# A change to a kernel

A Trainium2 kernel in raw Bass. Each change is traced through the code before it is run; then its result is given, and at the end why.

## The inputs

From the reference program:

~~~python
kernel_name = 'mk_seq_postln_d1_jaxref_r8_73e5c8'
~~~

The reference program's inputs, by name, type and shape:

~~~text
L0_attn_x: float32 [2, 1024, 256]
L0_attn_w_dkv: float32 [256, 64]
L0_attn_w_kr: float32 [256, 64]
L0_attn_w_uk: float32 [64, 2048]
L0_attn_w_uv: float32 [64, 2048]
L0_attn_w_dq: float32 [256, 192]
L0_attn_w_qr: float32 [192, 1024]
L0_attn_w_uq: float32 [192, 2048]
L0_attn_w_o: float32 [2048, 256]
L0_ffn_w1: float32 [682, 256]
L0_ffn_w3: float32 [682, 256]
L0_ffn_w2: float32 [256, 682]
~~~

## The kernel

This version passes the check below. Parts that the changes do not touch are left out, as marked.

~~~python
import math
from contextlib import ExitStack
import numpy as np
import concourse.bass as bass
from concourse import mybir
B, S, D = 2, 1024, 256
H, DR, DN, DV = 16, 64, 128, 128
KVR, QR = 64, 192
HID = 682
THETA = 10000.0
EPS = 1e-5
P = 128
QT = S // P
KT = S // P
KC = D // P
PAIRS = H // 2
HALF = S // 2
GROUPS = 4
HT = -(-HID // P)
LAST = HID - (HT - 1) * P
W = 3 * HT * D
PROB_UP = 2.0 ** 14
VAL_UP = 2.0 ** 8
TILES = 4 * 4
EXP0, PT0, LO0, PV0, OUT0, ROW0, Y0, STORED0 = 2, 4, 2, 1, 1, 1, 2, 1
def rope_tables():
    inv = np.float32(1.0) / np.float32(THETA) ** (np.arange(0, DR, 2, dtype=np.float32) / np.float32(DR))
    ang = np.arange(S, dtype=np.float32)[:, None] * inv[None, :].astype(np.float32)
    cos = np.cos(ang.astype(np.float64)).astype(np.float32).T
    sin = np.sin(ang.astype(np.float64)).astype(np.float32).T
    return np.ascontiguousarray(np.tile(cos, (4, 1))), np.ascontiguousarray(np.tile(sin, (4, 1)))
def build(nc, x, w_dkv, w_kr, w_uk, w_uv, w_dq, w_qr, w_uq, w_o, w1, w3, w2, cos, sin, out):
    F = mybir.dt.float32
    R = mybir.dt.float32r
    F16 = mybir.dt.float16
    I32 = mybir.dt.int32
    ALU = mybir.AluOpType
    ACT = mybir.ActivationFunctionType
    AX = mybir.AxisListType
    SCALE = 1.0 / math.sqrt(DR + DN)
    x_v = x.rearrange("b (t p) d -> b p t d", p=P)
    out_v = out.rearrange("b (t p) d -> b p t d", p=P)
    wo_v = w_o.rearrange("(h n) d -> n h d", n=DV)
    ternary = nc.dram_tensor("ternary", [P, W], F, kind="Internal").ap()
    ctx = ExitStack()
    with ctx:
        def sem(name):
            return ctx.enter_context(nc.semaphore(name))
        def sb(stack, name, shape, dt):
            return stack.enter_context(nc.sbuf_tensor(name, shape, dt))
# ... lines 51 to 53 left out
        def lay(start, *tensors):
            made, at = [], start
            for name, shape, dt in tensors:
                made.append(nc.alloc_sbuf_tensor_at(name, shape, dt, offset=base + at))
                at += -(-math.prod(shape[1:]) * (2 if dt == F16 else 4) // 64) * 64
            top[0] = max(top[0], at)
            return made, at
# ... lines 61 to 75 left out
        def rows_in(slot):
            return QO[:, slot:slot + 3:2, :].rearrange("p s (t d) -> p s t d", d=D)
        xr, res, x1, yo = rows_in(1), rows_in(5), rows_in(9), rows_in(13)
        def tok(rows, t):
            return rows[:, t // 4, t % 4, :]
        (Q_hi, Q_lo, probs), SHARED_AT = lay(
            HEAD_AT, ("Q_hi", [P, 2, S], R), ("Q_lo", [P, 2, S], R), ("probs", [P, 2, S], F))
        (TT,), _ = lay(HEAD_AT, ("TT", [P, W], R))
        (PT_hi, PT_lo), _ = lay(SHARED_AT, ("PT_hi", [P, 2, 2, KT, HALF], F16), ("PT_lo", [P, 2, 2, KT, HALF], F16))
        (xq, xT, tcos, tsin, wkv_raw, wkv, wdq, wdq_b), WORK_AT = lay(
            SHARED_AT, ("xq", [P, QT, D], F), ("xT", [P, KC, S], F), ("tcos", [P, S], F), ("tsin", [P, S], F),
            ("wkv_raw", [P, KC, P], F), ("wkv", [P, KC, P], F), ("wdq", [P, KC, QR], F),
            ("wdq_b", [P, KC, 2, QR - P], F))
# ... lines 89 to 91 left out
        (qmul,), _ = lay(MUL_AT, ("qmul", [P, 4, S], F))
        (Kf, kmul), _ = lay(MUL_AT, ("Kf", [P, S], F), ("kmul", [P, 2, S], F))
        (turned,), _ = lay(SHARED_AT, ("turned", [P, 2, S], F))
        (x1T_hi, x1T_lo, g_hi, g_lo), _ = lay(
            WORK_AT, ("x1T_hi", [P, KC, HALF], R), ("x1T_lo", [P, KC, HALF], R),
            ("g_hi", [P, HT, HALF], R), ("g_lo", [P, HT, HALF], R))
        act = QO[:, 0, :].rearrange("p (t q) -> p t q", t=2)
        gate = QO[:, 2, :].rearrange("p (t q) -> p t q", t=2)
        (wuq_a, wuq_b, wuk, wuv, wo, wqr), AT = lay(
            QO_AT, ("wuq_a", [P, H * DN], F), ("wuq_b", [QR - P, H * DN], F), ("wuk", [KVR, H * DN], F),
            ("wuv", [KVR, H * DV], F), ("wo", [P, H, D], F), ("wqr", [P, 2, H * DR], F))
        (ones, asum), AT = lay(AT, ("ones", [P, P], F), ("asum", [P, 4], F))
        assert AT <= HEAD_AT
        (tern,), AT = lay(HEAD_AT, ("tern", [P, W], R))
        (below,), AT = lay(AT, ("below", [P, HT * D], F))
        assert AT <= SHARED_AT
        (w13, w2n, wT), _ = lay(WORK_AT, ("w13", [P, 2, HT, D], F), ("w2n", [P, KC, HT * P], F), ("wT", [P, 2, 384], F))
        assert top[0] <= 4 * arena.shape[1], (top[0], 4 * arena.shape[1])
        Sa = ctx.enter_context(nc.psum_tensor("Sa", [P, S], F))
        Sb = ctx.enter_context(nc.psum_tensor("Sb", [P, S], F))
        Ta = ctx.enter_context(nc.psum_tensor("Ta", [P, HALF], F))
        Tb = ctx.enter_context(nc.psum_tensor("Tb", [P, HALF], F))
        Oa = ctx.enter_context(nc.psum_tensor("Oa", [P, HALF], F))
        Ob = ctx.enter_context(nc.psum_tensor("Ob", [P, HALF], F))
        SS, TS, OS = (Sa, Sb), (Ta, Tb), (Oa, Ob)
        SQ = (Sa[:, 0:HALF], Sa[:, HALF:S], Sb[:, 0:HALF], Sb[:, HALF:S])
        held = sem("held")
        const_ready = sem("const_ready")
        w_qk_in, w_o_in, w_qr_in, w_ff_in = sem("w_qk_in"), sem("w_o_in"), sem("w_qr_in"), sem("w_ff_in")
        pad_ready = sem("pad_ready")
        wt_ps, wt_sb = sem("wt_ps"), sem("wt_sb")
        prod_ps, prod_hi, prod_lo = sem("prod_ps"), sem("prod_hi"), sem("prod_lo")
        qr_hi, qr_lo = sem("qr_hi"), sem("qr_lo")
        ff_sum, ff_mean, ff_step = sem("ff_sum"), sem("ff_mean"), sem("ff_step")
        ff_tern, ff_ps, ff_sb, ff_out = sem("ff_tern"), sem("ff_ps"), sem("ff_sb"), sem("ff_out")
# ... lines 127 to 148 left out
        def hold(eng, s, value):
            eng.wait_ge(s, value)
            eng.sem_inc(held, 1)
        @block.sync
        def _(sp):
            sp.dma_start(wuq_a[:, :], w_uq[0:P, :]).then_inc(w_qk_in, 16)
            sp.dma_start(wuq_b[:, :], w_uq[P:QR, :]).then_inc(w_qk_in, 16)
            sp.dma_start(wuk[:, :], w_uk).then_inc(w_qk_in, 16)
            sp.dma_start(wuv[:, :], w_uv).then_inc(w_qk_in, 16)
            sp.dma_start(wo[:, :, :], wo_v).then_inc(w_o_in, 16)
            sp.wait_ge(pad_ready, 3)
            for i, w in enumerate((w1, w3)):
                sp.dma_start(w13[:, i, 0:HT - 1, :],
                             w[0:(HT - 1) * P, :].rearrange("(t p) d -> p t d", p=P)).then_inc(w_ff_in, 16)
                sp.dma_start(w13[0:LAST, i, HT - 1, :], w[(HT - 1) * P:HID, :]).then_inc(w_ff_in, 16)
            sp.dma_start(w2n[:, :, 0:HID], w2.rearrange("(t p) h -> p t h", p=P)).then_inc(w_ff_in, 16)
            sp.dma_start(wqr[:, 0, :], w_qr[0:P, :]).then_inc(w_qr_in, 16)
            sp.dma_start(wqr[0:64, 1, :], w_qr[P:QR, :]).then_inc(w_qr_in, 16)
            sp.dma_start(wqr[64:128, 1, :], w_qr[P:QR, :]).then_inc(w_qr_in, 16)
            with sp.Fori(0, B) as b:
                sp.wait_ge(pv_done, b * 2 * PAIRS + PV0)
                sp.dma_start(xq[:, :, :], x_v[b]).then_inc(proj_in, 16)
                for kc in range(KC):
                    sp.dma_start(wkv_raw[:, kc, 0:DR], w_kr[kc * P:(kc + 1) * P, :]).then_inc(proj_in, 16)
                    sp.dma_start(wkv_raw[:, kc, DR:P], w_dkv[kc * P:(kc + 1) * P, :]).then_inc(proj_in, 16)
                    sp.dma_start(wdq[:, kc, :], w_dq[kc * P:(kc + 1) * P, :]).then_inc(proj_in, 16)
                sp.dma_start(tcos[:, :], cos).then_inc(proj_in, 16)
                sp.dma_start(tsin[:, :], sin).then_inc(proj_in, 16)
                for g in range(GROUPS):
                    if g == 1:
                        hold(sp, y_ready, b * 2 + Y0)
                    if g == 3:
                        hold(sp, y_stored, b + STORED0)
                    for j in range(2):
                        sp.wait_ge(rope_sum, b * 2 * GROUPS + 2 * g + j + 1)
                        for s in range(4):
                            sp.dma_start(QO[32 * j:32 * j + 32, 4 * g + s, :],
                                         turned[32 * s:32 * s + 32, j, :]).then_inc(turned_out[j], 16)
                sp.wait_ge(q_split_lo, b * H + 4)
                for h in range(2):
                    sp.dma_start(xr[:, h, :, :], x_v[b][:, 4 * h:4 * h + 4, :]).then_inc(xr_in, 16)
                sp.wait_ge(ff_out, 16)
                sp.wait_ge(pt_ps, b * 2 * TILES * PAIRS + 2 * TILES * PAIRS + PT0)
                sp.dma_start(TT[:, :].bitcast(F), ternary).then_inc(tt_in, 16)
        @block.gpsimd
        def _(pool):
            nc.gpsimd.memset(ident[:, :], 0.0).then_inc(const_ready, 1)
            nc.gpsimd.memset(ones[:, :], 1.0).then_inc(const_ready, 1)
            nc.gpsimd.memset(minus_half[:, :], -0.5).then_inc(const_ready, 1)
            pool.wait_ge(const_ready, 3)
            nc.gpsimd.affine_select(out=ident[:, :], in_=ident[:, :], compare_op=ALU.not_equal, fill=1.0, base=0,
                                    pattern=[[-1, P]], channel_multiplier=1).then_inc(const_ready, 1)
            for i in range(2):
                nc.gpsimd.memset(w13[:, i, HT - 1, :], 0.0).then_inc(pad_ready, 1)
            nc.gpsimd.memset(w2n[:, :, HID:HT * P], 0.0).then_inc(pad_ready, 1)
            pool.sem_inc(y_stored, STORED0)
            with pool.Fori(0, B) as b:
                def split_low(tile, pair, a):
                    pool.wait_ge(q_split_hi, pair * 2 + a + 1)
                    nc.gpsimd.tensor_tensor(Q_lo[:, a, :], QO[:, tile, :], Q_hi[:, a, :].bitcast(F),
                                            ALU.subtract).then_inc(q_split_lo, 1)
                for g in range(GROUPS):
                    for j, op in enumerate((ALU.subtract, ALU.add)):
                        pool.wait_ge(rope_mul, b * 4 * GROUPS + 4 * g + j + 3)
                        if g >= 1:
                            pool.wait_ge(turned_out[j], b * 64 * GROUPS + 64 * g)
                        nc.gpsimd.tensor_tensor(turned[:, j, :], qmul[:, 2 * j, :], qmul[:, 2 * j + 1, :],
                                                op).then_inc(rope_sum, 1)
                    if g == 1:
                        for a in range(2):
                            split_low(a, b * PAIRS, a)
                def widen(group, h):
                    hold(pool, rden_ready, group + 1)
                    src = rden[:, h].rearrange("p a t -> p t a").unsqueeze(3).broadcast_to([P, 4, 2, KVR])
                    nc.gpsimd.tensor_scalar(rden_wide[:, :, :, :], src, 1.0, 1.0, ALU.mult,
                                            ALU.mult).then_inc(wide_ready, 1)
                def pair_pool(p, first, last):
                    pair = b * PAIRS + p
                    if not first:
                        widen(pair * 2 - 1, 1)
                    widen(pair * 2, 0)
                    if not last:
                        for a in range(2):
                            split_low(p * 2 + 2 + a, pair + 1, a)
                pair_pool(0, True, False)
                with pool.Fori(1, PAIRS - 1) as p:
                    pair_pool(p, False, False)
                pair_pool(PAIRS - 1, False, True)
                widen(b * PAIRS * 2 + 2 * PAIRS - 1, 1)
                def power(h, n):
                    pool.wait_ge(ln_step, n)
                    nc.gpsimd.tensor_tensor(rstd[:, 4 * h:4 * h + 4], ve[:, 4 * h:4 * h + 4], minus_half[:, :],
                                            ALU.pow).then_inc(ln_pow, 1)
                for h in range(2):
                    power(h, b * 4 + h + 1)
                for h in range(2):
                    for t in range(HT):
                        pool.wait_ge(ghi_done, b * 2 * HT + HT * h + t + 1)
                        nc.gpsimd.tensor_tensor(g_lo[:, t, :], gate[:, t % 2, :], g_hi[:, t, :].bitcast(F),
                                                ALU.subtract).then_inc(glo_done, 1)
                    power(h, b * 4 + 3 + h)
                    pool.wait_ge(y_ready, b * 2 + h + 1 + Y0)
                    nc.gpsimd.dma_start(out_v[b][:, 4 * h:4 * h + 4, :], yo[:, h, :, :]).then_inc(y_out, 16)
                pool.wait_ge(y_out, b * 32 + 32)
                pool.sem_inc(y_stored, 1)
        @block.scalar
        def _(act_):
            def copy(o, i, scale=1.0):
                return nc.scalar.activation(o, i, ACT.Copy, scale=scale)
            act_.sem_inc(exp_done, EXP0)
            act_.sem_inc(row_ready, ROW0)
            def weights_out(h):
                act_.wait_ge(wt_ps, h + 1)
                if h >= 2:
                    act_.wait_ge(prod_ps, h - 1)
                copy(wT[:, h % 2, :], TS[h % 2][:, 0:384]).then_inc(wt_sb, 1)
            def product_high(j):
                act_.wait_ge(prod_ps, 2 * j + 2)
                tile = 4 * (j // 2) + 2 + j % 2
                copy(Wq_hi[:, tile, :, :], OS[j % 2][:, 0:256].rearrange("p (c m) -> p c m", c=2)).then_inc(prod_hi, 1)
            weights_out(0)
            weights_out(1)
            for h in range(2, H):
                weights_out(h)
                if h % 2 == 0:
                    product_high(h // 2 - 1)
            product_high(PAIRS - 1)
            act_.wait_ge(w_qr_in, 48)
            for j in range(2):
                for c in range(2):
                    src = wqr[:, c, :].rearrange("p (g m two) -> p two g m", two=2, m=P)[:, j]
                    copy(Wq_hi[:, j::4, c, :], src).then_inc(qr_hi, 1)
            for n in range(9):
                act_.wait_ge(ff_ps, n + 1)
                copy(tern[:, n * HALF:(n + 1) * HALF], SQ[n % 4]).then_inc(ff_sb, 1)
            act_.wait_ge(ff_sb, 9)
            act_.dma_start(ternary, tern[:, :].bitcast(F)).then_inc(ff_out, 16)
            with act_.Fori(0, B) as b:
                for n in range(4):
                    act_.wait_ge(xT_ps, b * 4 + n + 1)
                    copy(xT[:, n % 2, n // 2 * HALF:(n // 2 + 1) * HALF], (Ta, Tb, Oa, Ob)[n][:, :]).then_inc(xT_sb, 1)
                act_.wait_ge(kv_ps, b + 1)
                copy(Kf[64:128, :], Sa[64:128, :]).then_inc(k_lat, 1)
                act_.wait_ge(cqa_ps, b + 1)
                copy(cq_hi[:, :], Sb[:, :], SCALE).then_inc(cq_hid, 1)
                act_.wait_ge(cqb_ps, b + 1)
                for n in range(2):
                    copy(cq_s[:, n * HALF:(n + 1) * HALF], TS[n][:, :], SCALE).then_inc(cq_hid, 1)
                act_.wait_ge(k_lat, b + 1)
                act_.wait_ge(k_step, b * 11 + 4)
                copy(K_hi[:, :], Kf[:, :]).then_inc(k_hi, 1)
                act_.wait_ge(v_ps, b + 1)
                copy(V_hi[:, :, :], Oa[:, :].rearrange("p (k c) -> p k c", k=KT)).then_inc(v_hi, 1)
                def split_high(tile, pair, a, free):
                    if free is not None:
                        act_.wait_ge(scores_ready, free)
                    copy(Q_hi[:, a, :], QO[:, tile, :]).then_inc(q_split_hi, 1)
                for g in range(GROUPS):
                    if g == 1:
# ... lines 308 to 310 left out
                    for i in range(2):
                        act_.wait_ge(q_ps, b * 4 * GROUPS + 4 * g + 3 + i)
                        for n in range(2):
                            for a in range(2):
                                bank = (TS, OS)[i][n]
                                copy(QO[64:128, 4 * g + 2 * i + a, n * HALF:(n + 1) * HALF],
                                     bank[64 * a:64 * a + 64, :]).then_inc(lat_out, 1)
                    if g == 1:
                        act_.wait_ge(ff_out, 16)
                        act_.wait_ge(lat_out, b * 8 * GROUPS + 8)
                        for j in range(2):
# ... lines 322 to 324 left out
                def exponent(tile, n):
                    act_.wait_ge(max_ready, tile + 1)
                    act_.wait_ge(pt_ps, tile * 2 + 2)
                    nc.scalar.activation(probs[:, n % 2, :], SS[n % 2][:, :], ACT.Exp, bias=nmax[:, n % 4:n % 4 + 1],
                                         accum_out=den[:, n // 8 % 2, n // 4 % 2, n % 4:n % 4 + 1]).then_inc(exp_done, 1)
                def transposed_high(tile, n):
                    for j in range(2):
                        act_.wait_ge(pt_ps, PT0 + tile * 2 + j + 1)
                        dst = PT_hi[:, n // 8, n // 4 % 2, 4 * j:4 * j + 4, n % 4 * P:n % 4 * P + P]
                        copy(dst, TS[j][:, :].rearrange("p (k q) -> p k q", k=4), PROB_UP).then_inc(pt_hi, 1)
                def row_out(group):
                    act_.wait_ge(row_ps, group + 1)
                    act_.wait_ge(out_ready, group + 1)
                    copy(rden_row[:, :], Ob[:, :]).then_inc(row_ready, 1)
                def pair_act(p, first, last):
                    pair = b * PAIRS + p
                    t0 = pair * TILES
                    for n in range(TILES):
                        if not (last and n == TILES - 1):
                            exponent(t0 + n + 1, n + 1)
                        transposed_high(t0 + n, n)
                        if n in (3, 11) and not (first and n == 3):
                            row_out(pair * 2 + (n // 8) - 1)
                        if n in (10, 14) and not last:
                            split_high(p * 2 + 2 + n // 12, pair + 1, n // 12, t0 + (12 if n == 10 else 16))
# ... lines 350 to 358 left out
                def x1_high(h):
                    act_.wait_ge(x1T_ps, b * 2 + h + 1)
                    for c in range(KC):
                        copy(x1T_hi[:, c, :], TS[c][:, :]).then_inc(x1T_hid, 1)
                for h in range(2):
                    x1_high(h)
                    for t in range(HT):
# ... lines 366 to 369 left out
                        bank = (Oa[:, :], Sa[:, 0:HALF])[t % 2]
                        nc.scalar.activation(act[:, t % 2, :], bank, ACT.Silu, scale=ffs[:, 0:1]).then_inc(silu_done, 1)
                        act_.wait_ge(gate_done, u + 1)
                        if h == 1 and t == 0:
                            act_.wait_ge(y_ps, b * 8 + 4)
                        copy(g_hi[:, t, :], gate[:, t % 2, :]).then_inc(ghi_done, 1)
        @block.vector
        def _(dve):
            dve.sem_inc(pt_lo, LO0)
            dve.sem_inc(out_ready, OUT0)
            dve.sem_inc(y_ready, Y0)
            def product_low(j):
                dve.wait_ge(prod_hi, j + 1)
                tile = 4 * (j // 2) + 2 + j % 2
                bank = OS[j % 2]
                nc.vector.tensor_tensor(Wq_lo[:, tile, :, :], bank[:, 0:256].rearrange("p (c m) -> p c m", c=2),
                                        Wq_hi[:, tile, :, :].bitcast(F), ALU.subtract)
                nc.vector.tensor_copy(Wvo[:, j, :], bank[:, 256:512]).then_inc(prod_lo, 1)
            ff = (w13[:, 0, :, :].rearrange("p t d -> p (t d)"), w13[:, 1, :, :].rearrange("p t d -> p (t d)"),
                  w2n[:, :, :].rearrange("p t h -> p (t h)"))
            def absolute_sums():
                dve.wait_ge(w_ff_in, 80)
                dve.wait_ge(pad_ready, 3)
                for i in range(3):
                    nc.vector.tensor_reduce(asum[:, i:i + 1], ff[i], AX.X, ALU.add,
                                            apply_absolute_value=True).then_inc(ff_sum, 1)
            def ternary_scales():
                dve.wait_ge(ff_mean, 1)
                nc.vector.tensor_scalar(ffs[:, 0:3], Sa[:, 0:3], 1.0 / (HID * D), None, ALU.mult).then_inc(ff_step, 1)
                dve.wait_ge(ff_step, 1)
                nc.vector.tensor_scalar(ffs[:, 3:6], ffs[:, 0:3], 0.5, None, ALU.mult).then_inc(ff_step, 1)
                nc.vector.tensor_tensor(ffs[:, 6:7], ffs[:, 1:2], ffs[:, 2:3], ALU.mult).then_inc(ff_step, 1)
                dve.wait_ge(ff_step, 3)
            def ternary_weight(i):
                if i:
                    dve.wait_ge(ff_tern, i)
                nc.vector.tensor_scalar(below[:, :], ff[i], -1.0, ffs[:, 3 + i:4 + i], ALU.mult, ALU.is_gt).then_inc(ff_step, 1)
                dve.wait_ge(ff_step, 4 + i)
                nc.vector.scalar_tensor_tensor(ff[i], ff[i], ffs[:, 3 + i:4 + i], below[:, :], ALU.is_gt,
                                               ALU.subtract).then_inc(ff_tern, 1)
            for j in range(5):
                product_low(j)
            absolute_sums()
            product_low(5)
            ternary_scales()
            product_low(6)
            ternary_weight(0)
            product_low(7)
            ternary_weight(1)
            ternary_weight(2)
            for j in range(2):
                for c in range(2):
                    dve.wait_ge(qr_hi, 2 * j + c + 1)
                    src = wqr[:, c, :].rearrange("p (g m two) -> p two g m", two=2, m=P)[:, j]
                    nc.vector.tensor_tensor(Wq_lo[:, j::4, c, :], src, Wq_hi[:, j::4, c, :].bitcast(F),
                                            ALU.subtract).then_inc(qr_lo, 1)
            with dve.Fori(0, B) as b:
                dve.wait_ge(proj_in, b * 144 + 144)
# ... lines 428 to 430 left out
                for a in range(2):
                    nc.vector.tensor_copy(wdq_b[:, :, a, :], wdq[:, :, P:QR]).then_inc(w_small, 1)
                K0 = b * 11
                dve.wait_ge(kv_ps, b + 1)
                nc.vector.tensor_tensor(kmul[0:64, 0, :], Sa[0:64, :], tcos[0:64, :], ALU.mult)
                nc.vector.tensor_tensor(kmul[32:64, 1, :], Sa[0:32, :], tsin[0:32, :], ALU.mult).then_inc(k_step, 1)
                nc.vector.tensor_tensor(kmul[0:32, 1, :], Sa[32:64, :], tsin[32:64, :], ALU.mult).then_inc(k_step, 1)
                dve.wait_ge(k_step, K0 + 2)
                nc.vector.tensor_tensor(Kf[0:32, :], kmul[0:32, 0, :], kmul[0:32, 1, :], ALU.subtract).then_inc(k_step, 1)
                nc.vector.tensor_tensor(Kf[32:64, :], kmul[32:64, 0, :], kmul[32:64, 1, :], ALU.add).then_inc(k_step, 1)
                dve.wait_ge(cq_hid, b * 3 + 1)
                nc.vector.scalar_tensor_tensor(cq_lo[:, :], Sb[:, :], SCALE, cq_hi[:, :].bitcast(F), ALU.mult,
                                               ALU.subtract).then_inc(cq_lod, 1)
                dve.wait_ge(cq_hid, b * 3 + 3)
                for n in range(2):
                    low = cq_s[64:128, n * HALF:(n + 1) * HALF]
                    nc.vector.scalar_tensor_tensor(low, TS[n][64:128, :], SCALE, low.bitcast(F), ALU.mult,
                                                   ALU.subtract).then_inc(cq_lod, 1)
                dve.wait_ge(k_lat, b + 1)
                nc.vector.tensor_reduce(vscale[64:128, 0:1], Kf[64:128, :], AX.X, ALU.max,
                                        apply_absolute_value=True).then_inc(k_step, 1)
                dve.wait_ge(k_step, K0 + 5)
                nc.vector.tensor_scalar(vscale[64:128, 1:2], vscale[64:128, 0:1], 1e-30, None, ALU.max).then_inc(k_step, 1)
                dve.wait_ge(k_step, K0 + 6)
                nc.vector.tensor_scalar(vscale[64:128, 0:1].bitcast(I32), vscale[64:128, 1:2].bitcast(I32),
                                        0x7F800000, None, ALU.bitwise_and).then_inc(k_step, 1)
                dve.wait_ge(k_step, K0 + 7)
                nc.vector.reciprocal(vscale[64:128, 2:3], vscale[64:128, 0:1]).then_inc(k_step, 1)
# ... lines 459 to 477 left out
                def maximum(tile, n):
                    dve.wait_ge(scores_ready, tile + 1)
                    nc.vector.tensor_reduce(nmax[:, n % 4:n % 4 + 1], SS[n % 2][:, :], AX.X, ALU.max,
                                            negate=True).then_inc(max_ready, 1)
                def transposed_low(tile, n):
                    for j in range(2):
                        dve.wait_ge(pt_hi, tile * 2 + j + 1)
                        place = (slice(None), n // 8, n // 4 % 2, slice(4 * j, 4 * j + 4), slice(n % 4 * P, n % 4 * P + P))
                        nc.vector.scalar_tensor_tensor(PT_lo[place], TS[j][:, :].rearrange("p (k q) -> p k q", k=4),
                                                       PROB_UP, PT_hi[place], ALU.mult, ALU.subtract).then_inc(pt_lo, 1)
                def reciprocal(group, h):
                    dve.wait_ge(exp_done, EXP0 + group * 8 + 8)
                    nc.vector.reciprocal(rden[:, h], den[:, h]).then_inc(rden_ready, 1)
                def normalise(group, pair_row, h):
                    dve.wait_ge(pv_done, PV0 + group + 1)
                    dve.wait_ge(row_ready, ROW0 + group + 1)
                    nc.vector.scalar_tensor_tensor(QO[:, pair_row, h * HALF:(h + 1) * HALF], Oa[:, :], vscale[:, 3:4],
                                                   rden_row[:, :], ALU.mult, ALU.mult).then_inc(out_ready, 1)
# ... lines 496 to 517 left out
                def statistics(t, n):
                    nc.vector.bn_stats(stats[:, t, :], tok(res, t)).then_inc(att_res, 1)
                    hold(dve, att_res, n + 2)
                    nc.vector.bn_aggr(mv[:, t, :], stats[:, t, :]).then_inc(att_res, 1)
                def add_eps(h, n):
                    dve.wait_ge(att_res, n)
                    nc.vector.tensor_scalar(ve[:, 4 * h:4 * h + 4], mv[:, 4 * h:4 * h + 4, 1], EPS, None,
                                            ALU.add).then_inc(ln_step, 1)
                A0 = b * 48
                def attention_rows(h):
                    for t in range(4 * h, 4 * h + 4):
                        dve.wait_ge(att_ps, b * 8 + t + 1)
                        nc.vector.tensor_tensor(tok(res, t), SQ[t % 4][:, 0:D], tok(xr, t), ALU.add).then_inc(att_res, 1)
                        dve.wait_ge(att_res, A0 + 3 * t + 1)
                        statistics(t, A0 + 3 * t)
                    add_eps(h, A0 + 12 * h + 12)
                def first_norm(h):
                    dve.wait_ge(ln_pow, b * 4 + h + 1)
                    for t in range(4 * h, 4 * h + 4):
                        nc.vector.tensor_scalar(tok(x1, t), tok(res, t), mv[:, t, 0:1], rstd[:, t:t + 1],
                                                ALU.subtract, ALU.mult).then_inc(x1_ready, 1)
# ... lines 539 to 542 left out
                def x1_low(h):
                    for c in range(KC):
                        dve.wait_ge(x1T_hid, b * 4 + 2 * h + c + 1)
                        nc.vector.tensor_tensor(x1T_lo[:, c, :], TS[c][:, :], x1T_hi[:, c, :].bitcast(F),
                                                ALU.subtract).then_inc(x1T_lod, 1)
                def gates(h):
                    for t in range(HT):
                        u = b * 2 * HT + HT * h + t
                        dve.wait_ge(silu_done, u + 1)
                        if HT * h + t >= 2:
                            dve.wait_ge(glo_done, u - 1)
                        bank = (Ob[:, :], Sa[:, HALF:S])[t % 2]
                        nc.vector.tensor_tensor(gate[:, t % 2, :], bank, act[:, t % 2, :], ALU.mult).then_inc(gate_done, 1)
                def results(h):
                    for t in range(4 * h, 4 * h + 4):
                        n = A0 + 24 + 3 * t
                        dve.wait_ge(y_ps, b * 8 + t + 1)
                        nc.vector.scalar_tensor_tensor(tok(res, t), SQ[2 + t % 2][:, 0:D], ffs[:, 6:7],
                                                       tok(x1, t), ALU.mult, ALU.add).then_inc(att_res, 1)
                        dve.wait_ge(att_res, n + 1)
                        statistics(t, n)
# ... lines 564 to 578 left out
        def _(pe):
            mm = nc.tensor.matmul
            pe.sem_inc(pt_ps, PT0)
            pe.sem_inc(pv_done, PV0)
            pe.wait_ge(const_ready, 4)
            pe.wait_ge(w_qk_in, 64)
            def turn_weights(h):
                if h >= 2:
                    pe.wait_ge(wt_sb, h - 1)
                bank, cols = TS[h % 2], slice(h * DN, (h + 1) * DN)
                nc.tensor.transpose(bank[:, 0:128], wuq_a[:, cols], ident[:, :])
                nc.tensor.transpose(bank[:, 128:192], wuq_b[:, cols], ident[0:64, 0:64])
                nc.tensor.transpose(bank[:, 192:256], wuq_b[:, cols], ident[0:64, 0:64])
                nc.tensor.transpose(bank[:, 256:320], wuk[:, cols], ident[0:64, 0:64])
                nc.tensor.transpose(bank[:, 320:384], wuv[:, cols], ident[0:64, 0:64]).then_inc(wt_ps, 1)
            def weight_products(h):
                pe.wait_ge(wt_sb, h + 1)
                j, a = h // 2, h % 2
                if a == 0 and j >= 2:
                    pe.wait_ge(prod_lo, j - 1)
                w, bank = wT[:, a, :], OS[j % 2]
                mm(bank[:, 64 * a:64 * a + 64], w[:, 0:128], w[:, 256:320], start=True, stop=True)
                mm(bank[:, 128 + 64 * a:192 + 64 * a], w[:, 128:256], w[:, 256:320], start=True, stop=True)
                mm(bank[64 * a:64 * a + 64, 256:512], w[:, 320:384], wo[:, h, :], start=True, stop=True).then_inc(prod_ps, 1)
            turn_weights(0)
            turn_weights(1)
            pe.wait_ge(w_o_in, 16)
            for h in range(H):
                weight_products(h)
                if h == 11:
                    pe.wait_ge(ff_sum, 3)
                    mm(Sa[:, 0:3], ones[:, :], asum[:, 0:3], start=True, stop=True).then_inc(ff_mean, 1)
                if h + 2 < H:
                    turn_weights(h + 2)
            for n in range(9):
                pe.wait_ge(ff_tern, n // 3 + 1)
                if n >= 4:
                    pe.wait_ge(ff_sb, n - 3)
                for k in range(4):
                    i = 4 * (n % 3) + k
                    if n < 6:
                        src = w13[:, n // 3, i % HT, i // HT * P:i // HT * P + P]
                    else:
                        src = w2n[:, i % KC, i // KC * P:i // KC * P + P]
                    last = nc.tensor.transpose(SQ[n % 4][:, k * P:(k + 1) * P], src, ident[:, :])
                last.then_inc(ff_ps, 1)
            pe.wait_ge(qr_lo, 4)
            pe.wait_ge(prod_lo, PAIRS)
            pe.wait_ge(ff_sb, 9)
            with pe.Fori(0, B) as b:
                pe.wait_ge(proj_in, b * 144 + 144)
                for n in range(4):
# ... lines 631 to 635 left out
                def project(outs, lhs, signal):
                    for n in range(2):
                        if signal is kv_ps:
                            pe.wait_ge(xT_sb, b * 4 + 2 * n + 2)
                        for kc in range(KC):
                            last = mm(outs[n], lhs(kc), xT[:, kc, n * HALF:(n + 1) * HALF],
                                      start=(kc == 0), stop=(kc == KC - 1))
                    last.then_inc(signal, 1)
                project((Sa[:, 0:HALF], Sa[:, HALF:S]), lambda kc: wkv[:, kc, :], kv_ps)
                pe.wait_ge(y_ready, b * 2 + Y0)
                project((Sb[:, 0:HALF], Sb[:, HALF:S]), lambda kc: wdq[:, kc, 0:P], cqa_ps)
                project((Ta[:, :], Tb[:, :]), lambda kc: wdq_b[:, kc, :, :], cqb_ps)
                def turn_values():
                    hold(pe, k_step, b * 11 + 10)
                    for k in range(KT):
                        last = nc.tensor.transpose(Oa[:, k * KVR:(k + 1) * KVR], kmul[64:128, 0, k * P:(k + 1) * P],
                                                   ident[64:128, 64:128])
                    last.then_inc(v_ps, 1)
                for g in range(GROUPS):
                    for j in range(4):
                        if g == 0 and j == 0:
                            pe.wait_ge(k_lat, b + 1)
# ... lines 658 to 680 left out
                        last.then_inc(q_ps, 1)
                def scores(tile, n, pair):
                    a, q = n // 4 % 2, (n // 8 * 4 + n % 4) * P
                    if n in (0, 4):
                        pe.wait_ge(q_split_lo, pair * 2 + a + 1)
                    pe.wait_ge(exp_done, tile + 1)
                    bank = SS[n % 2]
                    for k, (w, c) in enumerate(((Q_hi, K_hi), (Q_hi, K_lo), (Q_lo, K_hi))):
                        for m in range(2):
                            last = mm(bank[:, m * HALF:(m + 1) * HALF], w[:, a, q:q + P], c[:, m * HALF:(m + 1) * HALF],
                                      start=(k == 0), stop=(k == 2))
                    last.then_inc(scores_ready, 1)
                def transpose_probs(tile, n):
                    pe.wait_ge(exp_done, EXP0 + tile + 1)
                    for j in range(2):
                        pe.wait_ge(pt_lo, tile * 2 + j + 1)
                        for k in range(4):
                            last = nc.tensor.transpose(TS[j][:, k * P:(k + 1) * P],
                                                       probs[:, n % 2, (4 * j + k) * P:(4 * j + k + 1) * P], ident[:, :])
                        last.then_inc(pt_ps, 1)
                def values(group, h, k):
                    if k == 0:
                        pe.wait_ge(pt_lo, LO0 + group * 16 + 16)
                        pe.wait_ge(out_ready, group + 1)
                    for i, (v, pt) in enumerate(((V_hi, PT_hi), (V_lo, PT_hi), (V_hi, PT_lo))):
                        for a in range(2):
                            last = mm(Oa[64 * a:64 * a + 64, :], v[:, k, :], pt[:, h, a, k, :],
                                      start=(k == 0 and i == 0), stop=(k == KT - 1 and i == 2))
                    if k == KT - 1:
                        last.then_inc(pv_done, 1)
                def sums_to_rows(group):
                    pe.wait_ge(wide_ready, group + 1)
                    pe.wait_ge(row_ready, group + 1)
                    for t in range(4):
                        last = nc.tensor.transpose(Ob[:, t * P:(t + 1) * P], rden_wide[:, t], ident[:, :])
                    last.then_inc(row_ps, 1)
                def pair_pe(p, first, last):
                    pair = b * PAIRS + p
                    t0 = pair * TILES
                    for n in range(TILES):
                        if not (last and n >= TILES - 2):
                            scores(t0 + n + 2, (n + 2) % TILES, pair + (n + 2) // TILES)
                        transpose_probs(t0 + n, n)
                        if not (first and n < 8):
                            values(pair * 2 + n // 8 - 1, 1 - n // 8, n % 8)
                            if n % 8 == 2:
                                sums_to_rows(pair * 2 + n // 8 - 1)
# ... lines 728 to 750 left out
                def turn_x1(h):
                    pe.wait_ge(x1_ready, b * 8 + 4 * h + 4)
                    if h:
                        pe.wait_ge(x1T_lod, b * 4 + 2)
                    else:
                        pe.wait_ge(pt_lo, LO0 + b * 2 * TILES * PAIRS + 2 * TILES * PAIRS)
                    for c in range(KC):
                        for t in range(4):
                            last = nc.tensor.transpose(TS[c][:, t * P:(t + 1) * P],
                                                       tok(x1, 4 * h + t)[:, c * P:(c + 1) * P], ident[:, :])
                    last.then_inc(x1T_ps, 1)
# ... lines 762 to 806 left out
_INS = ['L0_attn_x', 'L0_attn_w_dkv', 'L0_attn_w_kr', 'L0_attn_w_uk', 'L0_attn_w_uv', 'L0_attn_w_dq',
        'L0_attn_w_qr', 'L0_attn_w_uq', 'L0_attn_w_o', 'L0_ffn_w1', 'L0_ffn_w3', 'L0_ffn_w2']
def kernel(**inputs):
# ... lines 810 to 815 left out
    for name, a in given:
        a = np.ascontiguousarray(a)
        arrays[name] = a
        args.append(nc.dram_tensor(name, a.shape, mybir.dt.from_np(a.dtype), kind="ExternalInput").ap())
    args.append(nc.dram_tensor("out_dram", (B, S, D), mybir.dt.float32, kind="ExternalOutput").ap())
# ... lines 821 to 824 left out
~~~

## The check

Each version is built for the chip and then run in the instruction-level simulator with its race detector on. The run must end, and the outputs must be finite and agree with the reference within bounds. A version can fail by a data race, a semaphore race, a deadlock, NaN or inf, wrong values, a read of memory that it has not written, or a refusal by the build. The simulator fills memory that was never written with NaN and refuses most reads of bytes that still belong to an earlier tile.

## Change 1, to the kernel above

~~~diff
--- before.py
+++ after.py
@@ -105,7 +105,9 @@
         (tern,), AT = lay(HEAD_AT, ("tern", [P, W], R))
         (below,), AT = lay(AT, ("below", [P, HT * D], F))
         assert AT <= SHARED_AT
-        (w13, w2n, wT), _ = lay(WORK_AT, ("w13", [P, 2, HT, D], F), ("w2n", [P, KC, HT * P], F), ("wT", [P, 2, 384], F))
+        (w13, w2n, wT, AT_sb), _ = lay(
+            WORK_AT, ("w13", [P, 2, HT, D], F), ("w2n", [P, KC, HT * P], F), ("wT", [P, 2, QR + 2 * KVR], F),
+            ("AT", [P, 2, 2, P], F))
         assert top[0] <= 4 * arena.shape[1], (top[0], 4 * arena.shape[1])
         Sa = ctx.enter_context(nc.psum_tensor("Sa", [P, S], F))
         Sb = ctx.enter_context(nc.psum_tensor("Sb", [P, S], F))
@@ -115,12 +117,16 @@
         Ob = ctx.enter_context(nc.psum_tensor("Ob", [P, HALF], F))
         SS, TS, OS = (Sa, Sb), (Ta, Tb), (Oa, Ob)
         SQ = (Sa[:, 0:HALF], Sa[:, HALF:S], Sb[:, 0:HALF], Sb[:, HALF:S])
+        FF = (SQ[2], SQ[3], Ta[:, :], Tb[:, :])
         held = sem("held")
         const_ready = sem("const_ready")
-        w_qk_in, w_o_in, w_qr_in, w_ff_in = sem("w_qk_in"), sem("w_o_in"), sem("w_qr_in"), sem("w_ff_in")
+        w_qk_in = (sem("w_qk_in0"), sem("w_qk_in1"))
+        w_o_in = (sem("w_o_in0"), sem("w_o_in1"), sem("w_o_in2"))
+        w_qr_in, w_ff_in = sem("w_qr_in"), sem("w_ff_in")
         pad_ready = sem("pad_ready")
         wt_ps, wt_sb = sem("wt_ps"), sem("wt_sb")
-        prod_ps, prod_hi, prod_lo = sem("prod_ps"), sem("prod_hi"), sem("prod_lo")
+        prod_ps, at_sb, wvo_sb, back_ps = sem("prod_ps"), sem("at_sb"), sem("wvo_sb"), sem("back_ps")
+        prod_hi, prod_lo = sem("prod_hi"), sem("prod_lo")
         qr_hi, qr_lo = sem("qr_hi"), sem("qr_lo")
         ff_sum, ff_mean, ff_step = sem("ff_sum"), sem("ff_mean"), sem("ff_step")
         ff_tern, ff_ps, ff_sb, ff_out = sem("ff_tern"), sem("ff_ps"), sem("ff_sb"), sem("ff_out")
@@ -151,17 +157,25 @@
             eng.sem_inc(held, 1)
         @block.sync
         def _(sp):
-            sp.dma_start(wuq_a[:, :], w_uq[0:P, :]).then_inc(w_qk_in, 16)
-            sp.dma_start(wuq_b[:, :], w_uq[P:QR, :]).then_inc(w_qk_in, 16)
-            sp.dma_start(wuk[:, :], w_uk).then_inc(w_qk_in, 16)
-            sp.dma_start(wuv[:, :], w_uv).then_inc(w_qk_in, 16)
-            sp.dma_start(wo[:, :, :], wo_v).then_inc(w_o_in, 16)
+            def absorbed_weights(part, heads):
+                cols = slice(heads[0] * DN, heads[1] * DN)
+                sp.dma_start(wuq_a[:, cols], w_uq[0:P, cols]).then_inc(w_qk_in[part], 16)
+                sp.dma_start(wuq_b[:, cols], w_uq[P:QR, cols]).then_inc(w_qk_in[part], 16)
+                sp.dma_start(wuk[:, cols], w_uk[:, cols]).then_inc(w_qk_in[part], 16)
+                sp.dma_start(wuv[:, cols], w_uv[:, cols]).then_inc(w_qk_in[part], 16)
+            def output_weights(part, heads):
+                sp.dma_start(wo[:, heads[0]:heads[1], :], wo_v[:, heads[0]:heads[1], :]).then_inc(w_o_in[part], 16)
+            absorbed_weights(0, (0, 4))
+            output_weights(0, (0, 4))
+            absorbed_weights(1, (4, H))
+            output_weights(1, (4, 8))
             sp.wait_ge(pad_ready, 3)
             for i, w in enumerate((w1, w3)):
                 sp.dma_start(w13[:, i, 0:HT - 1, :],
                              w[0:(HT - 1) * P, :].rearrange("(t p) d -> p t d", p=P)).then_inc(w_ff_in, 16)
                 sp.dma_start(w13[0:LAST, i, HT - 1, :], w[(HT - 1) * P:HID, :]).then_inc(w_ff_in, 16)
             sp.dma_start(w2n[:, :, 0:HID], w2.rearrange("(t p) h -> p t h", p=P)).then_inc(w_ff_in, 16)
+            output_weights(2, (8, H))
             sp.dma_start(wqr[:, 0, :], w_qr[0:P, :]).then_inc(w_qr_in, 16)
             sp.dma_start(wqr[0:64, 1, :], w_qr[P:QR, :]).then_inc(w_qr_in, 16)
             sp.dma_start(wqr[64:128, 1, :], w_qr[P:QR, :]).then_inc(w_qr_in, 16)
@@ -261,28 +275,50 @@
                 act_.wait_ge(wt_ps, h + 1)
                 if h >= 2:
                     act_.wait_ge(prod_ps, h - 1)
-                copy(wT[:, h % 2, :], TS[h % 2][:, 0:384]).then_inc(wt_sb, 1)
+                copy(wT[:, h % 2, :], TS[h % 2][:, 0:QR + 2 * KVR]).then_inc(wt_sb, 1)
+            def products_out(j):
+                act_.wait_ge(prod_ps, 2 * j + 2)
+                if j >= 2:
+                    act_.wait_ge(back_ps, j - 1)
+                bank = OS[j % 2]
+                copy(AT_sb[:, j % 2, 0, :], bank[:, 0:P])
+                copy(AT_sb[:, j % 2, 1, :].rearrange("p (c r) -> p c r", c=2),
+                     bank[:, P:QR].unsqueeze(1).broadcast_to([P, 2, QR - P])).then_inc(at_sb, 1)
             def product_high(j):
-                act_.wait_ge(prod_ps, 2 * j + 2)
+                act_.wait_ge(back_ps, j + 1)
                 tile = 4 * (j // 2) + 2 + j % 2
-                copy(Wq_hi[:, tile, :, :], OS[j % 2][:, 0:256].rearrange("p (c m) -> p c m", c=2)).then_inc(prod_hi, 1)
+                copy(Wq_hi[:, tile, :, :], SQ[j % 2][:, 0:256].rearrange("p (c m) -> p c m", c=2)).then_inc(prod_hi, 1)
+            ff = (w13[:, 0, :, :].rearrange("p t d -> p (t d)"), w13[:, 1, :, :].rearrange("p t d -> p (t d)"),
+                  w2n[:, :, :].rearrange("p t h -> p (t h)"))
+            def absolute_sum(i):
+                if i == 0:
+                    act_.wait_ge(w_ff_in, 80)
+                    act_.wait_ge(pad_ready, 3)
+                else:
+                    act_.wait_ge(ff_sum, i)
+                nc.scalar.activation(below[:, :], ff[i], ACT.Abs, accum_out=asum[:, i:i + 1]).then_inc(ff_sum, 1)
             weights_out(0)
             weights_out(1)
-            for h in range(2, H):
-                weights_out(h)
-                if h % 2 == 0:
+            for h in range(H):
+                if h % 2:
+                    products_out(h // 2)
+                elif h:
                     product_high(h // 2 - 1)
+                if h in (7, 8, 9):
+                    absolute_sum(h - 7)
+                if h + 2 < H:
+                    weights_out(h + 2)
             product_high(PAIRS - 1)
+            for n in range(9):
+                act_.wait_ge(ff_ps, n + 1)
+                copy(tern[:, n * HALF:(n + 1) * HALF], FF[n % 4]).then_inc(ff_sb, 1)
+            act_.wait_ge(ff_sb, 9)
+            act_.dma_start(ternary, tern[:, :].bitcast(F)).then_inc(ff_out, 16)
             act_.wait_ge(w_qr_in, 48)
             for j in range(2):
                 for c in range(2):
                     src = wqr[:, c, :].rearrange("p (g m two) -> p two g m", two=2, m=P)[:, j]
                     copy(Wq_hi[:, j::4, c, :], src).then_inc(qr_hi, 1)
-            for n in range(9):
-                act_.wait_ge(ff_ps, n + 1)
-                copy(tern[:, n * HALF:(n + 1) * HALF], SQ[n % 4]).then_inc(ff_sb, 1)
-            act_.wait_ge(ff_sb, 9)
-            act_.dma_start(ternary, tern[:, :].bitcast(F)).then_inc(ff_out, 16)
             with act_.Fori(0, B) as b:
                 for n in range(4):
                     act_.wait_ge(xT_ps, b * 4 + n + 1)
@@ -379,23 +415,17 @@
             dve.sem_inc(out_ready, OUT0)
             dve.sem_inc(y_ready, Y0)
             def product_low(j):
+                dve.wait_ge(at_sb, j + 1)
+                nc.vector.tensor_copy(Wvo[:, j, :], OS[j % 2][:, 256:512]).then_inc(wvo_sb, 1)
                 dve.wait_ge(prod_hi, j + 1)
                 tile = 4 * (j // 2) + 2 + j % 2
-                bank = OS[j % 2]
-                nc.vector.tensor_tensor(Wq_lo[:, tile, :, :], bank[:, 0:256].rearrange("p (c m) -> p c m", c=2),
-                                        Wq_hi[:, tile, :, :].bitcast(F), ALU.subtract)
-                nc.vector.tensor_copy(Wvo[:, j, :], bank[:, 256:512]).then_inc(prod_lo, 1)
+                nc.vector.tensor_tensor(Wq_lo[:, tile, :, :], SQ[j % 2][:, 0:256].rearrange("p (c m) -> p c m", c=2),
+                                        Wq_hi[:, tile, :, :].bitcast(F), ALU.subtract).then_inc(prod_lo, 1)
             ff = (w13[:, 0, :, :].rearrange("p t d -> p (t d)"), w13[:, 1, :, :].rearrange("p t d -> p (t d)"),
                   w2n[:, :, :].rearrange("p t h -> p (t h)"))
-            def absolute_sums():
-                dve.wait_ge(w_ff_in, 80)
-                dve.wait_ge(pad_ready, 3)
-                for i in range(3):
-                    nc.vector.tensor_reduce(asum[:, i:i + 1], ff[i], AX.X, ALU.add,
-                                            apply_absolute_value=True).then_inc(ff_sum, 1)
             def ternary_scales():
                 dve.wait_ge(ff_mean, 1)
-                nc.vector.tensor_scalar(ffs[:, 0:3], Sa[:, 0:3], 1.0 / (HID * D), None, ALU.mult).then_inc(ff_step, 1)
+                nc.vector.tensor_scalar(ffs[:, 0:3], Sb[:, 0:3], 1.0 / (HID * D), None, ALU.mult).then_inc(ff_step, 1)
                 dve.wait_ge(ff_step, 1)
                 nc.vector.tensor_scalar(ffs[:, 3:6], ffs[:, 0:3], 0.5, None, ALU.mult).then_inc(ff_step, 1)
                 nc.vector.tensor_tensor(ffs[:, 6:7], ffs[:, 1:2], ffs[:, 2:3], ALU.mult).then_inc(ff_step, 1)
@@ -407,16 +437,12 @@
                 dve.wait_ge(ff_step, 4 + i)
                 nc.vector.scalar_tensor_tensor(ff[i], ff[i], ffs[:, 3 + i:4 + i], below[:, :], ALU.is_gt,
                                                ALU.subtract).then_inc(ff_tern, 1)
-            for j in range(5):
+            for j in range(PAIRS):
                 product_low(j)
-            absolute_sums()
-            product_low(5)
-            ternary_scales()
-            product_low(6)
-            ternary_weight(0)
-            product_low(7)
-            ternary_weight(1)
-            ternary_weight(2)
+                if j == 4:
+                    ternary_scales()
+                if j >= 5:
+                    ternary_weight(j - 5)
             for j in range(2):
                 for c in range(2):
                     dve.wait_ge(qr_hi, 2 * j + c + 1)
@@ -581,36 +607,34 @@
             pe.sem_inc(pt_ps, PT0)
             pe.sem_inc(pv_done, PV0)
             pe.wait_ge(const_ready, 4)
-            pe.wait_ge(w_qk_in, 64)
             def turn_weights(h):
+                if h in (0, 4):
+                    pe.wait_ge(w_qk_in[h // 4], 64)
                 if h >= 2:
                     pe.wait_ge(wt_sb, h - 1)
                 bank, cols = TS[h % 2], slice(h * DN, (h + 1) * DN)
                 nc.tensor.transpose(bank[:, 0:128], wuq_a[:, cols], ident[:, :])
                 nc.tensor.transpose(bank[:, 128:192], wuq_b[:, cols], ident[0:64, 0:64])
-                nc.tensor.transpose(bank[:, 192:256], wuq_b[:, cols], ident[0:64, 0:64])
-                nc.tensor.transpose(bank[:, 256:320], wuk[:, cols], ident[0:64, 0:64])
-                nc.tensor.transpose(bank[:, 320:384], wuv[:, cols], ident[0:64, 0:64]).then_inc(wt_ps, 1)
+                nc.tensor.transpose(bank[:, 192:256], wuk[:, cols], ident[0:64, 0:64])
+                nc.tensor.transpose(bank[:, 256:320], wuv[:, cols], ident[0:64, 0:64]).then_inc(wt_ps, 1)
             def weight_products(h):
+                if h in (0, 4, 8):
+                    pe.wait_ge(w_o_in[h // 4], 16)
                 pe.wait_ge(wt_sb, h + 1)
                 j, a = h // 2, h % 2
                 if a == 0 and j >= 2:
+                    pe.wait_ge(at_sb, j - 1)
+                    pe.wait_ge(wvo_sb, j - 1)
+                w, bank = wT[:, a, :], OS[j % 2]
+                mm(bank[64 * a:64 * a + 64, 0:QR], w[:, 192:256], w[:, 0:QR], start=True, stop=True)
+                mm(bank[64 * a:64 * a + 64, 256:512], w[:, 256:320], wo[:, h, :], start=True, stop=True).then_inc(prod_ps, 1)
+            def turn_products(j):
+                pe.wait_ge(at_sb, j + 1)
+                if j >= 2:
                     pe.wait_ge(prod_lo, j - 1)
-                w, bank = wT[:, a, :], OS[j % 2]
-                mm(bank[:, 64 * a:64 * a + 64], w[:, 0:128], w[:, 256:320], start=True, stop=True)
-                mm(bank[:, 128 + 64 * a:192 + 64 * a], w[:, 128:256], w[:, 256:320], start=True, stop=True)
-                mm(bank[64 * a:64 * a + 64, 256:512], w[:, 320:384], wo[:, h, :], start=True, stop=True).then_inc(prod_ps, 1)
-            turn_weights(0)
-            turn_weights(1)
-            pe.wait_ge(w_o_in, 16)
-            for h in range(H):
-                weight_products(h)
-                if h == 11:
-                    pe.wait_ge(ff_sum, 3)
-                    mm(Sa[:, 0:3], ones[:, :], asum[:, 0:3], start=True, stop=True).then_inc(ff_mean, 1)
-                if h + 2 < H:
-                    turn_weights(h + 2)
-            for n in range(9):
+                nc.tensor.transpose(SQ[j % 2][:, 0:P], AT_sb[:, j % 2, 0, :], ident[:, :])
+                nc.tensor.transpose(SQ[j % 2][:, P:2 * P], AT_sb[:, j % 2, 1, :], ident[:, :]).then_inc(back_ps, 1)
+            def turn_ternary(n):
                 pe.wait_ge(ff_tern, n // 3 + 1)
                 if n >= 4:
                     pe.wait_ge(ff_sb, n - 3)
@@ -620,11 +644,26 @@
                         src = w13[:, n // 3, i % HT, i // HT * P:i // HT * P + P]
                     else:
                         src = w2n[:, i % KC, i // KC * P:i // KC * P + P]
-                    last = nc.tensor.transpose(SQ[n % 4][:, k * P:(k + 1) * P], src, ident[:, :])
+                    last = nc.tensor.transpose(FF[n % 4][:, k * P:(k + 1) * P], src, ident[:, :])
                 last.then_inc(ff_ps, 1)
-            pe.wait_ge(qr_lo, 4)
-            pe.wait_ge(prod_lo, PAIRS)
-            pe.wait_ge(ff_sb, 9)
+            turn_weights(0)
+            turn_weights(1)
+            for h in range(H):
+                weight_products(h)
+                if h == 9:
+                    pe.wait_ge(ff_sum, 3)
+                    mm(Sb[:, 0:3], ones[:, :], asum[:, 0:3], start=True, stop=True).then_inc(ff_mean, 1)
+                if h % 2 == 0 and h:
+                    turn_products(h // 2 - 1)
+                if h + 2 < H:
+                    turn_weights(h + 2)
+                if h == 14:
+                    for n in range(2):
+                        turn_ternary(n)
+            turn_products(PAIRS - 1)
+            for n in range(2, 9):
+                turn_ternary(n)
+            pe.wait_ge(ff_sb, 8)
             with pe.Fori(0, B) as b:
                 pe.wait_ge(proj_in, b * 144 + 144)
                 for n in range(4):
@@ -642,6 +681,7 @@
                                       start=(kc == 0), stop=(kc == KC - 1))
                     last.then_inc(signal, 1)
                 project((Sa[:, 0:HALF], Sa[:, HALF:S]), lambda kc: wkv[:, kc, :], kv_ps)
+                pe.wait_ge(ff_sb, 9)
                 pe.wait_ge(y_ready, b * 2 + Y0)
                 project((Sb[:, 0:HALF], Sb[:, HALF:S]), lambda kc: wdq[:, kc, 0:P], cqa_ps)
                 project((Ta[:, :], Tb[:, :]), lambda kc: wdq_b[:, kc, :, :], cqb_ps)
@@ -651,6 +691,8 @@
                         last = nc.tensor.transpose(Oa[:, k * KVR:(k + 1) * KVR], kmul[64:128, 0, k * P:(k + 1) * P],
                                                    ident[64:128, 64:128])
                     last.then_inc(v_ps, 1)
+                pe.wait_ge(qr_lo, 4)
+                pe.wait_ge(prod_lo, PAIRS)
                 for g in range(GROUPS):
                     for j in range(4):
                         if g == 0 and j == 0:
~~~

### Trace

1. Hunks in order.
 - `lay`: wT shrinks to 320 columns and AT_sb [P,2,2,P] is added.
 - `FF` = Sb low, Sb high, Ta, Tb. `w_qk_in` and `w_o_in` become tuples; `at_sb`, `wvo_sb`, `back_ps` are added.
 - SP: weight loads split by heads; `output_weights(2)` follows the FF loads.
 - ACT: `products_out`, `product_high` from SQ[0/1], `absolute_sum`, a new loop order, tern copies from FF before the wqr copies.
 - DVE: `product_low` split, absolute sums removed, scales read Sb.
 - PE: products formed as 64x192 rows, `turn_products`, `turn_ternary`, waits moved into the batch loop.

2. Space. w13 is 2·6·256·4 = 12288 bytes, w2n 6144, wT 2560, AT_sb 2048, in all 23040 from WORK_AT. The x1T/g group at the same start takes 4096+4096+12288+12288 = 32768. The top therefore does not rise.

3. Does the new product give the old layout? `mm(bank[64 * a:64 * a + 64, 0:QR], w[:, 192:256], w[:, 0:QR])` has stationary [128,64] (wuk turned) and moving [128,192] (wuq turned). The output is 64 partitions by 192 columns. Both heads fill all 128 partitions. ACT copies columns 0:128, then columns 128:192 twice through a zero step. Transposed, SQ[j%2][:,0:128] is [qr, (a,kvr)] and columns 128:256 are [(c, qr tail), (a,kvr)]. The old bank had head a at 64a and 128+64a, with the tail duplicated down the partitions. The layouts agree. wuv is at 256:320 and is used as `w[:, 256:320]`.

4. Operands. Outputs start at partition 0 or 64 and each stays in one 2 KiB bank. Two `start=True` groups share a bank and quadrants, but each is a single matmul on disjoint columns; the Trainium skill's PSUM page says such a start clears bits and not data, so the first result survives. ACT and DVE read PSUM, which is legal. `AT_sb` is fp32 and the transpose output is fp32.

5. Loads. `w_qk_in[0]` gets 4·16 = 64 and turn_weights(0) waits for it; `w_qk_in[1]` gets 64 and turn_weights(4) waits. Columns 512:2048 cover heads 4 to 15. `w_o_in[h // 4]` at h = 0, 4, 8 picks 0, 1, 2, each 16, covering heads 0:4, 4:8 and 8:16. No wait sees a mixture of loads beyond its full total.

6. Can OS be overwritten while read? For j=2 (Oa), PE waits `at_sb` 1 and `wvo_sb` 1, the ACT and DVE readers of j=0. For j=7 it waits 6 and 6, the readers of j=5. DVE's Wvo copy waits `at_sb` j+1, so ACT and DVE never read that bank together. The first ACT copy carries no increment, but the second follows it on the same strict FIFO engine. Closed.

7. AT_sb and SQ[0/1]. products_out(2) waits `back_ps` 1, so turn_products(0) has read its slot. turn_products(2) waits `prod_lo` 1, which follows both readers of SQ[0]. product_low(j) waits `prod_hi` j+1 before sharing the bank. wT: weights_out(h) waits `prod_ps` h-1, the end of head h-2. TS: turn_weights(h) waits `wt_sb` h-1. All hold at h = 2, 9 and 15.

8. Is there a cycle near the FF sums? PE at h=9 runs weight_products(9) (`prod_ps` 10), then waits `ff_sum` 3. ACT reaches its third sum in iteration 9 after products_out(4), which needs `prod_ps` 10 and `back_ps` 3, given at PE h=6. ACT iteration 8 needs `back_ps` 4 (PE h=8), `wt_ps` 11 (turned at PE h=8) and `prod_ps` 9. ACT iteration 7 needs `prod_ps` 8, `w_ff_in` 80 and `wt_ps` 10. SP issues the FF loads after `pad_ready` 3, which depends on pool memsets alone. `w_o_in[2]` is issued later but waits for nothing more. No cycle.

9. Is there a cycle near h=14? turn_ternary(0) needs `ff_tern` 1: DVE after product_low(5), needing `at_sb` 6 (ACT 11) and `prod_hi` 6 (ACT 12, `back_ps` 6 at PE h=12). `ff_mean` came at h=9. turn_products(7) needs `at_sb` 8 from ACT 15 and `prod_lo` 6. Then product_high(7), product_low(7), ternary_weight(1) after product_low(6), and ternary_weight(2) all follow. Blocks n=4..8 need `ff_sb` 1..5, given by ACT after product_high(7). It drains. The later wqr copies wait only on a load.

10. Absolute sums. ACT writes `below` and `asum`; each later sum waits `ff_sum` i. Input is behind `w_ff_in` 80 and `pad_ready` 3. DVE lost those two waits, yet its first ff access follows `ff_mean`, which follows PE's `ff_sum` 3. DVE's write of `below` is behind the same chain. Abs with an accumulator output has the form the Exp call already uses; only the summation order changes, and a threshold flip is remote.

11. FF banks. Sb[:,0:3] is read by the scales before `ff_tern` 1, so n=0 may write SQ[2]. n=2 writes Ta after weight_products(15), which waits `wt_sb` 16, so both weight readers are done. n=4..7 reuse banks behind `ff_sb` 1..4; n=8 reuses SQ[2] behind `ff_sb` 5, whose fifth copy read n=4.

12. Entry to the loop with only `ff_sb` 8. The xT banks, per ACT's copy, are Ta, Tb, Oa, Ob. Ta and Tb last held n=6 and n=7, copied by 8. Could DVE still be reading Ob in Wvo(7), now that `prod_lo` 8 is moved down? PE waited `ff_tern` 3 for n=6; that increment is from ternary_weight(2), after product_low(7) on the DVE, which the skill's PSUM page calls strict FIFO. So Oa, Ob and Sa are all released. n=8 sits in Sb, and `pe.wait_ge(ff_sb, 9)` stands before the Sb projection.

13. Moved `qr_lo` 4 and `prod_lo` 8. Wq is used for q in the g loop after them; the kv, cqa and cqb projections use wkv and wdq. wqr lies inside QO (57344 of 65536 bytes), whose loop writes come after `q_ps` or rope work, while DVE and ACT finish their wqr reads before entering the loop. kmul and Kf may lie over w13; they are written after `kv_ps`, later than all PE transposes. The constants stay satisfied at b=1, as nothing clears them.

14. tern overlaps Q_hi and probs. The store is issued after `ff_sb` 9, and ACT waits `ff_out` 16 at g==1; the lines printed after that wait are partly omitted. TT also waits `ff_out`. Hidden parts of the projections and MUL_AT cannot be judged.

15. Weighing: no fault appears. The riskiest new access is PE writing Oa/Ob/Sa at loop entry without `prod_lo` 8; `pe.wait_ge(ff_tern, n // 3 + 1)` at n=6 closes it through DVE order. The forecast is a pass.

Verdict before the run: it passes the check (chance of passing: 88 in 100).

### Result

The version passed the check.

## Why change 1 passed

A near version failed with a data race:

~~~text
PsumBankConflict: PSUM bank conflict (core 0): Activation READ(Oa) and the earlier DVE READ(Oa) both use PSUM bank 6, partitions 0-31, and nothing orders them: the earlier instruction is DVE instruction #1 and engine Activation is only synchronized with DVE instructions through #0.
Prior Instruction I-1760 : DVE TensorCopy wait:S[prod_ps]>=2 out=[dt.float32@Wvo_52_set:[[2048, 128], [1, 256]]] in=[dt.float32@Oa_set+256:[[512, 128], [1, 256]]]  update:S[wvo_sb]++1
Current Instruction I-512 : ACT Activation wait:S[prod_ps]>=2 out=[dt.float32@AT_108_set:[[512, 128], [1, 128]]] in=[dt.float32@Oa_set:[[512, 128], [1, 128]], 0, 1, 0] func=ActivationFunctionType.Copy 
~~~

From that version to this one:

~~~diff
--- before.py
+++ after.py
@@ -416,5 +416,5 @@
             dve.sem_inc(y_ready, Y0)
             def product_low(j):
-                dve.wait_ge(prod_ps, 2 * j + 2)
+                dve.wait_ge(at_sb, j + 1)
                 nc.vector.tensor_copy(Wvo[:, j, :], OS[j % 2][:, 256:512]).then_inc(wvo_sb, 1)
                 dve.wait_ge(prod_hi, j + 1)
~~~

The easiest place to break is Oa or Ob after a pair of heads. ACT reads columns 0:192 in `products_out(j)`, and DVE reads 256:512 of the same bank for `Wvo`. The columns are disjoint, but the Trainium skill's PSUM page and the message both count bank and partitions, reads against reads included.

`dve.wait_ge(at_sb, j + 1)` keeps them apart: `at_sb` rises on the second of ACT's two copies, and ACT is strict FIFO. The near version had `dve.wait_ge(prod_ps, 2 * j + 2)`, so at j=0 both engines started on `prod_ps` 2. Its message names exactly this pair, I-1760 (DVE, Oa+256) and I-512 (ACT, Oa), in bank 6.

The other direction is closed too. ACT's next read of Oa, at j=2, waits `prod_ps` 6; PE raises that only after `pe.wait_ge(wvo_sb, j - 1)`, here 1. In the earlier kernel DVE's two reads came after `dve.wait_ge(prod_hi, j + 1)`, raised by ACT's only read of that bank for the pair.

The released banks at loop entry also hold: `ff_tern` 3 follows `product_low(7)` on DVE. By the skill page, overlapping reads of this kind raise an error on the chip and mostly return wrong data; neither version was run there.

The trace in hindsight. The forecast was right. Step 6 decides it: it quotes the `at_sb` j+1 wait and concludes that ACT and DVE do not read the bank together, which is the point the near version loses. Its values for j=2 and j=7 recount correctly. Step 15 ranks loop entry as the riskiest access, but step 6 already covers the place that the near version broke. Steps 13 and 14 lean partly on left-out lines: the position of `kmul`, and what follows ACT's `ff_out` wait. The pass settles those for the simulator, along with the threshold doubt of step 10 on this input.

To carry over. When one engine's read of a PSUM bank is split between two engines that read the same partitions, check that one reader waits for the other's last read, not merely for the matmul, even where the columns are disjoint; then check that the bank's next writer waits for both.
